# A change to a kernel

A Trainium2 kernel in raw Bass. Each change is traced through the code before it is run; then its result is given, and at the end why.

## The inputs

The reference program's inputs, by name, type and shape:

~~~text
L0_attn_hidden_states: float32 [4, 512, 512]
L0_attn_q_weight: float32 [512, 512]
L0_attn_q_scale: float32 [512]
L0_attn_k_weight: float32 [128, 512]
L0_attn_k_scale: float32 [128]
L0_attn_v_weight: float32 [128, 512]
L0_attn_v_scale: float32 [128]
L0_attn_o_weight: float32 [512, 512]
L0_attn_o_scale: float32 [512]
L0_ffn_w1: float32 [1792, 512]
L0_ffn_mean_w1: float32 [1792, 512]
L0_ffn_w2: float32 [512, 1792]
L0_ffn_mean_w2: float32 [512, 1792]
L0_ffn_w3: float32 [1792, 512]
L0_ffn_mean_w3: float32 [1792, 512]
~~~

## The kernel

This version passes the check below. Parts that the changes do not touch are left out, as marked.

~~~python
import numpy as np
import concourse.bass as bass
from concourse import mybir
from contextlib import ExitStack
FP32 = mybir.dt.float32
FP32R = mybir.dt.float32r
BF16 = mybir.dt.bfloat16
I32 = mybir.dt.int32
I8 = mybir.dt.int8
ALU = mybir.AluOpType
ACT = mybir.ActivationFunctionType
AX = mybir.AxisListType
P = 128
BATCH, SEQ, HID = 4, 512, 512
HEADS, KV_HEADS = 32, 8
HEAD_DIM = HID // HEADS
REP = HEADS // KV_HEADS
GROUPS = BATCH * KV_HEADS
INTER = 1792
KT = HID // P
TT = SEQ // P
NT = BATCH * TT
IT = INTER // P
QT, KTILE, VTILE, OT = 0, 4, 5, 6
WTILES = 10
BIT_IN = 768
EPS = 1e-5
FLT_MAX = float(np.finfo(np.float32).max)
# ... lines 29 to 33 left out
J_ORDER = (0, 2, 1, 3)
RING3 = (4, 5, 7)
ITEMS = (KTILE, QT, QT + 1, QT + 2, QT + 3, VTILE)
SLICES = KV_HEADS * TT
# ... lines 38 to 48 stand in the diff
    if not isinstance(value, int) or value > 0:
        eng.wait_ge(sem, value)
def settle(eng):
    eng.nop(nofuse=True)
Y_RING = 2
RING = 4
class Chain:
    def __init__(self, eng, sem):
        self.eng, self.sem, self.base, self.k, self.saved = eng, sem, 0, 0, 0
    def link(self, ins):
        ins.then_inc(self.sem, 1)
        self.k += 1
        self.eng.wait_ge(self.sem, self.base + self.k)
# ... lines 62 to 67 left out
def decoder_layer(nc, x, q_w, q_s, k_w, k_s, v_w, v_s, o_w, o_s, w1, m1, w2, m2, w3, m3, out):
    ctx = ExitStack()
    def sem(name):
        return ctx.enter_context(nc.semaphore(name))
    def sems(name, n):
        return [sem(f"{name}{i}") for i in range(n)]
    def region(scope):
        return lambda name, shape, dt=FP32: scope.enter_context(nc.sbuf_tensor(name, shape, dt))
    q_dram = nc.dram_tensor("q_stack", [GROUPS, REP, ROWS, SEQ], FP32, kind="Internal").ap()
    k_dram = nc.dram_tensor("k_stack", [GROUPS, ROWS, SEQ], FP32, kind="Internal").ap()
    fac_dram = nc.dram_tensor("factors", [2, WTILES, P], FP32, kind="Internal").ap()
    u_dram = nc.dram_tensor("weighted_values", [BATCH, KT, 2 * REP, 2 * HEAD_DIM, SEQ], FP32, kind="Internal").ap()
    rec_dram = nc.dram_tensor("reciprocals", [BATCH, HEADS, SEQ], FP32, kind="Internal").ap()
    x1_dram = nc.dram_tensor("residual", [NT, P, HID], FP32, kind="Internal").ap()
    keep = region(ctx)
    ident = keep("ident", [P, P])
    ident16 = keep("ident16", [P, P], BF16)
    half = keep("minus_half", [P, NT])
# ... lines 86 to 91 stand in the diff
    mid = region(until_c)
    stage = [mid(f"stage{p}", [P, 3, HID]) for p in range(RING)]
    wn, mn = stage[0::2], stage[1::2]
    v_sb = mid("v_sb", [P, GROUPS, TT, HEAD_DIM])
    dacc = mid("dacc", [P, 3, HID])
    yq = [mid(f"yq{s}", [P, SEQ]) for s in range(Y_RING)]
    q_slot = [mid(f"q_slot{s}", [P, 2, SEQ], FP32R) for s in range(4)]
    k_slot = [mid(f"k_slot{s}", [P, SEQ], FP32R) for s in range(4)]
# ... lines 100 to 102 left out
    u_sb = [mid(f"u_sb{s}", [P, SEQ]) for s in range(2)]
    with ExitStack() as scope:
        sb = region(scope)
        w_nat = sb("w_nat", [P, WTILES, HID])
        w_sgn = sb("w_sgn", [P, WTILES, HID], BF16)
    probs = [mid(f"probs{s}", [P, REP, SEQ]) for s in range(TT)]
    mid("below_late", [P, 1280])
    with ExitStack() as scope:
        sb = region(scope)
        xn = sb("xn", [P, TT, HID])
        signs = sb("signs_qkv", [P, KT, BIT_IN], FP32R)
        scl = sb("scl", [P, WTILES])
        wstat = sb("wstat", [P, 6, WTILES])
# ... lines 116 to 119 left out
        xh = sb("xh", [P, KT, SEQ], FP32R)
        xl = sb("xl", [P, KT, SEQ], FP32R)
# ... lines 122 to 126 left out
    late = region(ctx)
    wh = [late(f"wh{p}", [P, 2, HID], FP32R) for p in range(2)]
    wl = [late(f"wl{p}", [P, 2, HID], FP32R) for p in range(2)]
    dh = [late(f"dh{p}", [P, HID], FP32R) for p in range(2)]
    dl = [late(f"dl{p}", [P, HID], FP32R) for p in range(2)]
    w1T = late("w1T", [P, IT, HID])
    w3T = late("w3T", [P, IT, HID])
    w2T = late("w2T", [P, IT, HID])
    fxh = late("fxh", [P, KT, SEQ], FP32R)
    fxl = late("fxl", [P, KT, SEQ], FP32R)
    an = late("an", [P, TT, HID])
    ah = late("ah", [P, KT, SEQ], FP32R)
    al = late("al", [P, KT, SEQ], FP32R)
    x1 = late("x1", [P, TT, HID])
# ... lines 141 to 147 stand in the diff
    rstd2 = late("rstd2", [P, TT])
    with ExitStack() as scope:
        sb = region(scope)
        sb("below_sgn", [P, 2144])
        sgn = sb("sgn", [P, IT, 3, HID], I8)
    with ExitStack() as scope:
        sb = region(scope)
        gate = sb("gate", [P, SEQ])
        hh = [sb(f"hh{p}", [P, SEQ], FP32R) for p in range(2)]
        hl = [sb(f"hl{p}", [P, SEQ], FP32R) for p in range(2)]
        res = sb("res", [P, TT, HID])
    psum = ctx.enter_context(nc.psum_tensor("psum", [P, 8, 512], FP32))
    BANK = [psum[:, i, :] for i in range(8)]
    x_in = sems("x_in", BATCH)
    w_in = sems("w_in", 3)
# ... lines 163 to 168 stand in the diff
    fac_out = sem("fac_out")
    fac_in = sem("fac_in")
    facc_init = sem("facc_init")
    stat_ch = sem("stat_ch")
    rstd_ok = sem("rstd_ok")
    dve_ch = sem("dve_ch")
    xn_ok = sem("xn_ok")
    xT_ok = sem("xT_ok")
# ... lines 177 to 183 stand in the diff
    qh_ok = sem("qh_ok")
    ql_ok = sem("ql_ok")
    part_out = sems("part_out", Q_RING)
# ... lines 187 to 202 left out
    fw_in = sems("fw_in", 2)
    fd_ok = sem("fd_ok")
    fabs_ok = sem("fabs_ok")
    fsgn_ok = sem("fsgn_ok")
    facc_ok = sem("facc_ok")
# ... lines 208 to 226 left out
    dtot_ok = sem("dtot_ok")
# ... lines 228 to 241 left out
    hh_ok = sem("hh_ok")
    hl_ok = sem("hl_ok")
    d_mm = sem("d_mm")
# ... lines 245 to 251 stand in the diff
    NORM_STEP = KT + TT
    LAG = 4
    MT = KTILE + 2
    CREDIT = 4
    S_AHEAD = 14
    S_USES = GROUPS * 8
# ... lines 258 to 265 left out
    def stored(b, i):
        return STORES * ((5 * b + i) // Q_RING + 1)
    def load_group(eng, g, s, done):
        for h in range(2):
            eng.dma_start(q_slot[s][HALF * h:HALF * h + ROWS].bitcast(FP32),
                          q_dram[g, 2 * h:2 * h + 2].rearrange("j r t -> r j t")).then_inc(done, 16)
            eng.dma_start(k_slot[s][HALF * h:HALF * h + ROWS].bitcast(FP32), k_dram[g]).then_inc(done, 16)
# ... lines 273 to 296 stand in the diff
    def score_number(g, kt, j):
        return 16 * g + 4 * kt + J_ORDER.index(j)
    def ring_free(eng, user):
        n = ring_place[user] - len(RING3)
        if n < 0:
            return
        kind, *which = ring_users[n]
        if kind == "max":
            eng.wait_ge(sh_lo, which[0] + 1)
        elif kind == "score":
# ... lines 307 to 312 stand in the diff
            eng.wait_ge(oy_ok, which[0] + 1)
        else:
            eng.wait_ge(v_ok, which[0] + 1)
    @block.sync
    def _(sp):
        def load_tokens(b):
            sp.dma_start(xn[:], x[b].rearrange("(t p) c -> p t c", p=P)).then_inc(x_in[b], 16)
        def store_item(b, i):
            c = 5 * b + i
            m = ITEMS[i]
            hi, lo = q_hi[c % Q_RING][:].bitcast(FP32), q_lo[c % Q_RING][:].bitcast(FP32)
# ... lines 324 to 329 left out
            sp.dma_start(place((0, HEAD_DIM)[i == 0]), hi).then_inc(part_out[c % Q_RING], 16)
            sp.dma_start(place((HEAD_DIM, 2 * HEAD_DIM)[i == 0]), hi).then_inc(part_out[c % Q_RING], 16)
            sp.wait_ge(ql_ok, c + 1)
            sp.dma_start(place((2 * HEAD_DIM, 0)[i == 0]), lo).then_inc(part_out[c % Q_RING], 16)
        def group_stored(g):
            b, m = g // KV_HEADS, g % KV_HEADS // 2
# ... lines 336 to 342 stand in the diff
        store_item(0, 0)
        store_item(0, 1)
        sp.wait_ge(slot_init, 8 + V_SLOTS)
        for g in range(2):
            group_stored(g)
# ... lines 348 to 354 stand in the diff
            sp.wait_ge(fac_out, 16)
            sp.dma_start(fac_row[:].rearrange("p a t c -> p a (t c)"),
                         fac_dram[:, OT:].rearrange("a w p -> a (w p)").unsqueeze(0).to_broadcast([P, 2, KT * P])
                         ).then_inc(fac_in, 16)
        def load_shift(g, s):
            for part, ready in enumerate((sh_hi, sh_lo)):
                r = ROWS + part
                sp.wait_ge(ready, g + 1)
                sp.dma_start(q_slot[s][r:P:HALF].bitcast(FP32).rearrange("h j (t c) -> h (j t) c", c=P),
                             shift[s % 2][:, part, :].bitcast(FP32)).then_inc(shift_in[s], 16)
# ... lines 365 to 389 left out
        def load_reciprocals(b):
            sp.wait_ge(rec_ok, b + 1)
            settle(sp)
            sp.dma_start(rec_dram[bass.ds(b, 1)].rearrange("o h (q t) -> (o h q) t", q=TT), sums[:]).then_inc(rec_out, 16)
            sp.wait_ge(rec_out, 16 * (b + 1))
            settle(sp)
            for kt in range(KT):
                heads = rec_dram[bass.ds(b, 1), 2 * REP * kt:2 * REP * (kt + 1), :].rearrange("o h t -> (o h) t")
                sp.dma_start(al[:, kt, :].bitcast(FP32), heads.unsqueeze(1).to_broadcast([2 * REP, HEAD_DIM, SEQ])
# ... lines 399 to 410 stand in the diff
            if g < LAST_G:
                load_shift(g + 1, (s + 1) % 4)
            if g + 3 < GROUPS:
                positive(sp, t_mm, 16 * g)
# ... lines 415 to 418 left out
            if b + 1 < BATCH:
                for i in range(5):
                    if at <= ITEM_AT[i] + PRED_LAG + 3 < at + 4:
                        store_item(b + 1, i)
# ... lines 423 to 446 stand in the diff
        for g in range(GROUPS):
            sp_group(g)
        store_values(LAST_G, 3)
# ... lines 450 to 457 left out
        for p in range(2):
            sp.wait_ge(u_out[p], 16 * GROUPS // 2)
# ... lines 460 to 487 left out
        sp.wait_ge(out_done, 64 * BATCH)
    @block.gpsimd
    def _(pool):
# ... lines 491 to 495 left out
        nc.gpsimd.tensor_copy(ident16[:], ident[:]).then_inc(const_ok, 1)
        nc.gpsimd.memset(half[:], -0.5).then_inc(const_ok, 1)
        nc.gpsimd.memset(ones[:], 1.0).then_inc(const_ok, 1)
        pool.wait_ge(const_ok, 5)
        def token_factor(b):
            pool.wait_ge(stat_ch, 9 * (b + 1))
            c = slice(TT * b, TT * (b + 1))
            nc.gpsimd.tensor_tensor(rstd[:, c], ve[:, c], half[:, c], ALU.pow).then_inc(rstd_ok, 1)
# ... lines 504 to 511 left out
        nc.gpsimd.memset(dacc[:], 0.0).then_inc(facc_init, 1)
        def fill_values(g):
            nc.gpsimd.tensor_copy(v_slot[g % V_SLOTS][:, :, 0:HEAD_DIM], v_sb[:, g, :, :]).then_inc(vs_ok, 1)
        def norm_tokens(b, t):
# ... lines 516 to 519 left out
            nc.gpsimd.tensor_scalar(xn[:, t, :], xn[:, t, :], mv[:, n, 0:1], rstd[:, n:n + 1],
                                    ALU.subtract, ALU.mult).then_inc(xn_ok, 1)
# ... lines 522 to 528 left out
        def split_tokens(b, kt):
            pool.wait_ge(xe_ok, 4 * (b - 1) + kt + 1)
            if kt == 0:
                pool.wait_ge(q_mm, NI * b)
# ... lines 533 to 536 left out
            nc.gpsimd.tensor_tensor(lo, raw, hi.bitcast(FP32), ALU.subtract).then_inc(xl_ok, 1)
        def guard_item(b, i):
            n, m = NI * b + i, ITEMS[i]
            y, alt, mask = yq[n % 2][:], g_alt[n % 2][:], g_mask[n % 2][:]
            pool.wait_ge(yq_ok, n + 1)
# ... lines 542 to 546 left out
            nc.gpsimd.tensor_scalar(mask, y, wstat[:, 4, m:m + 1], 0.0, ALU.mult, ALU.is_equal).then_inc(mask_ok, 1)
        def split_item(b, i):
            c, n = 5 * b + i, NI * b + i
            pool.wait_ge(yg_ok, n + 1)
            if c >= Q_RING:
                pool.wait_ge(part_out[c % Q_RING], STORES * (c // Q_RING))
            nc.gpsimd.tensor_copy(q_hi[c % Q_RING][:], g_alt[n % 2][:]).then_inc(qh_ok, 1)
# ... lines 554 to 569 stand in the diff
                fill_values(g + 2)
            if b + 2 < BATCH and at in NORM_AT:
                norm_tokens(b + 2, NORM_AT.index(at))
            if b + 1 < BATCH:
                if SPLIT_AT <= at < SPLIT_AT + KT:
                    split_tokens(b + 1, at - SPLIT_AT)
                for i in range(NI):
                    if at == ITEM_AT[i] + GUARD_LAG:
                        guard_item(b + 1, i)
# ... lines 579 to 588 stand in the diff
        def norm_factor(b):
            pool.wait_ge(ve2_ok, b + 1)
            nc.gpsimd.tensor_tensor(rstd2[:], ve2[:], half[:, 0:TT], ALU.pow).then_inc(rstd2_ok, 1)
        norm_factor(0)
        def split_down(b, e, src, parity):
# ... lines 594 to 596 left out
            nc.gpsimd.tensor_copy(dh[parity][:], w2T[:, bass.ds(src, 1), :].rearrange("p o c -> p (o c)")
                                  ).then_inc(dh_ok, 1)
        pool.wait_ge(wT_ok, 3 * IT)
        with pool.Fori(0, BATCH - 1) as b:
# ... lines 601 to 605 left out
        with pool.Fori(0, IT // 2) as i:
            for p in range(2):
                split_down(BATCH - 1, 2 * i + p, 2 * i + p, p)
    @block.scalar
    def _(act):
# ... lines 611 to 641 stand in the diff
                act.wait_ge(part_out[i % Q_RING], STORES)
            nc.scalar.activation(q_hi[i % Q_RING][:], g_alt[i % 2][:], ACT.Copy).then_inc(qh_ok, 1)
        def values_out(b, bank):
# ... lines 645 to 658 stand in the diff
        for m in range(OT, WTILES):
            signs_out(m)
        def beside_out(user):
            kind, b, *which = user
            bank = ring_bank(user)
            if kind == "xT":
                kt = which[0]
                act.wait_ge(xT_ok, 4 * b + kt + 1)
# ... lines 667 to 673 stand in the diff
            act.wait_ge(aT_ok, 4 * b + kt + 1)
            positive(act, o_mm, 4 * b)
            nc.scalar.activation(ah[:, kt, :], an[:, kt, :], ACT.Copy).then_inc(ah_ok, 1)
        def hi_norm(b, kt):
            act.wait_ge(x2T_mm, 4 * b + kt + 1)
            positive(act, u_mm, IT * b)
# ... lines 680 to 702 stand in the diff
        def copy_u(g):
            act.wait_ge(pv_mm, 4 * g + 4)
            if g >= 2:
                act.wait_ge(u_out[g % 2], 16 * (g // 2))
            nc.scalar.activation(u_sb[g % 2][:], BANK[6], ACT.Copy).then_inc(u_ok, 1)
        for g in range(GROUPS):
            for kt in range(TT):
                act_slice(g, kt)
        copy_u(LAST_G)
        def weights_out(e):
            for k, dst in enumerate((w1T, w3T, w2T)):
                act.wait_ge(wT_mm, 3 * e + k + 1)
                nc.scalar.activation(dst[:, e, :], BANK[3 * (e % 2) + k], ACT.Copy).then_inc(wT_ok, 1)
        for p in range(2):
            act.wait_ge(u_out[p], 16 * GROUPS // 2)
# ... lines 718 to 724 left out
        def hi_gate_up(n, src, parity):
            if n is not None:
                act.wait_ge(u_mm, n - 1)
            for k, w in enumerate((w1T, w3T)):
                nc.scalar.activation(wh[parity][:, k, :], w[:, bass.ds(src, 1), :].rearrange("p o c -> p (o c)"),
                                     ACT.Copy).then_inc(wh_ok, 1)
        def act_tile(b, e, nxt, p):
# ... lines 732 to 734 left out
            nc.scalar.activation(gate[:], BANK[GATE], ACT.Silu).then_inc(silu_ok, 1)
            act.wait_ge(h_ok, CREDIT + n + 1)
            act.wait_ge(d_mm, CREDIT + n - 1)
            nc.scalar.activation(hh[p][:], gate[:], ACT.Copy).then_inc(hh_ok, 1)
# ... lines 739 to 756 left out
    def _(dve):
# ... lines 758 to 766 left out
        def token_means(b):
# ... lines 768 to 770 left out
            dve.wait_ge(stat_ch, 9 * b + 2 * TT)
            c = slice(TT * b, TT * (b + 1))
            v.tensor_scalar(ve[:, c], mv[:, c, 1], EPS, None, ALU.add).then_inc(stat_ch, 1)
# ... lines 774 to 780 stand in the diff
        def output_scales(c):
# ... lines 782 to 801 stand in the diff
            settle(dve)
            v.copy_predicated(g_alt[n % 2][:], g_mask[n % 2][:], yq[n % 2][:]).then_inc(yg_ok, 1)
        def guard(i):
            y, alt, mask, m = yq[i % 2][:], g_alt[i % 2][:], g_mask[i % 2][:], ITEMS[i]
            dve.wait_ge(yq_ok, i + 1)
# ... lines 807 to 809 left out
            v.tensor_scalar(mask, y, wstat[:, 4, m:m + 1], 0.0, ALU.mult, ALU.is_equal).then_inc(mask_ok, 1)
# ... lines 811 to 813 left out
        def lo_item(i):
            dve.wait_ge(qh_ok, i + 1)
            v.tensor_tensor(q_lo[i % Q_RING][:], g_alt[i % 2][:], q_hi[i % Q_RING][:].bitcast(FP32), ALU.subtract).then_inc(ql_ok, 1)
        for kt in range(KT):
            dve.wait_ge(xh_ok, kt + 1)
# ... lines 819 to 824 stand in the diff
            pair = psum[:, 2 * jj:2 * jj + 2, :]
            column = nmx[g % 2][:].rearrange("p (h j t) -> p h j t", h=2, j=2)[:, :, jj, q]
            v.tensor_reduce(column, pair, AX.X, ALU.max, negate=True).then_inc(s_max, 1)
        def split_shift(g):
# ... lines 829 to 831 left out
            src = BANK[ring_bank(("max", g))][0:REP * TT, 0:P]
            v.tensor_scalar(shift[g % 2][:, 0, :], src, -SHIFT_MAX, SHIFT_MAX, ALU.max, ALU.min).then_inc(sh_hi, 1)
            dve.wait_ge(sh_hi, g + 1)
            v.scalar_tensor_tensor(shift[g % 2][:, 1, :], src, -SHIFT_MAX, shift[g % 2][:, 0, :].bitcast(FP32),
                                   ALU.max, ALU.subtract).then_inc(sh_lo, 1)
        def invert_sums(b):
            dve.wait_ge(sums_in, 64 * (b + 1))
            v.reciprocal(sums[:], sums[:]).then_inc(rec_ok, 1)
# ... lines 840 to 843 left out
        def lo_attended(b, kt):
            dve.wait_ge(ah_ok, 4 * b + kt + 1)
            v.tensor_tensor(al[:, kt, :], an[:, kt, :], ah[:, kt, :].bitcast(FP32), ALU.subtract).then_inc(al_ok, 1)
# ... lines 847 to 851 left out
        def scale_output(b, t, bank):
# ... lines 853 to 855 left out
            v.tensor_tensor(oy[:], BANK[bank], row[0], ALU.mult).then_inc(oy_ok, 1)
            dve.wait_ge(oy_ok, 4 * b + t + 1)
        def guard_output(chain):
            y = oy[:]
            chain.link(v.tensor_tensor(o_alt[:], y, y, ALU.is_equal))
            chain.link(v.scalar_tensor_tensor(o_alt[:], o_alt[:], GUARD, y, ALU.mult, ALU.min))
            v.tensor_scalar(o_alt[:], o_alt[:], -GUARD, None, ALU.max)
            chain.link(v.scalar_tensor_tensor(o_mask[:], y, 0.0, row[1], ALU.mult, ALU.is_equal))
        def add_output(b, t, chain):
            settle(dve)
            chain.link(v.copy_predicated(o_alt[:], o_mask[:], oy[:]))
            if t == 0:
                dve.wait_ge(x_again, 16 * (b + 1))
            v.tensor_tensor(x1[:, t, :], x1[:, t, :], o_alt[:], ALU.add).then_inc(x1_ok, 1)
            dve.wait_ge(x1_ok, 4 * b + t + 1)
            chain.link(v.bn_stats(st2[:, t, :], x1[:, t, :]))
        def residual(b, t, chain):
            scale_output(b, t, 6 + t % 2)
            guard_output(chain)
            add_output(b, t, chain)
        def second_norm(b, chain):
            settle(dve)
            for t in range(TT):
                last = v.bn_aggr(mv2[:, t, :], st2[:, t, :])
            chain.link(last)
            v.tensor_scalar(ve2[:], mv2[:, :, 1], EPS, None, ALU.add).then_inc(ve2_ok, 1)
            dve.wait_ge(rstd2_ok, b + 1)
            dve.wait_ge(al_ok, 4 * (b + 1))
            for t in range(TT):
                v.tensor_scalar(an[:, t, :], x1[:, t, :], mv2[:, t, 0:1], rstd2[:, t:t + 1],
                                ALU.subtract, ALU.mult).then_inc(xn2_ok, 1)
# ... lines 887 to 893 stand in the diff
            v.tensor_scalar(coeff[:], BANK[MEAN_BANK][:, 0:3], 1.0 / (INTER * HID), None, ALU.mult).then_inc(coeff_ok, 1)
# ... lines 895 to 902 stand in the diff
                    maxima(n + a)
                if a == 0 and b + 2 < BATCH:
                    if STATS_AT <= at < STATS_AT + TT:
                        token_stats(b + 2, at - STATS_AT)
                    if at == AGGR_AT:
                        token_means(b + 2)
                if a == 0 and b + 1 < BATCH:
                    for i in range(NI):
                        if at == ITEM_AT[i] + PRED_LAG:
# ... lines 912 to 930 stand in the diff
                weight_means()
        for i in range(TT):
            token_stats(1, i)
# ... lines 934 to 938 left out
        for g in range(GROUPS):
            for kt in range(TT):
                dve_slice(g, kt)
        second_norm(0, c_chain)
        dve.wait_ge(coeff_ok, 1)
        dve.wait_ge(fsgn_ok, 3 * IT)
        for e in range(IT):
            slot = e % RING
            dve.wait_ge(m_in[slot], 48 * (e // RING + 1))
            for k in range(3):
                v.scalar_tensor_tensor(stage[slot][:, k, :], sgn[:, e, k, :], coeff[:, k:k + 1], stage[slot][:, k, :],
                                       ALU.mult, ALU.add).then_inc(w_ok, 1)
# ... lines 951 to 954 left out
        def lo_gate_up(done, src, parity):
            for k, w in enumerate((w1T, w3T)):
                dve.wait_ge(wh_ok, done + k + 1)
                v.tensor_tensor(wl[parity][:, k, :], w[:, bass.ds(src, 1), :].rearrange("p o c -> p (o c)"),
                                wh[parity][:, k, :].bitcast(FP32), ALU.subtract).then_inc(wl_ok, 1)
        def dve_tile(b, e, src, nxt, p):
# ... lines 961 to 963 left out
            v.tensor_tensor(gate[:], gate[:], BANK[UP], ALU.mult).then_inc(h_ok, 1)
            dve.wait_ge(hh_ok, n + 1)
            v.tensor_tensor(hl[p][:], gate[:], hh[p][:].bitcast(FP32), ALU.subtract).then_inc(hl_ok, 1)
            dve.wait_ge(dh_ok, n + 1)
            v.tensor_tensor(dl[p][:], w2T[:, bass.ds(src, 1), :].rearrange("p o c -> p (o c)"),
                            dh[p][:].bitcast(FP32), ALU.subtract).then_inc(dl_ok, 1)
            if nxt is not None:
                lo_gate_up(2 * (n + 2), nxt, p)
        def results(b):
            dve.wait_ge(d_mm, CREDIT + IT * (b + 1))
            dve.wait_ge(res_in, 16 * (b + 1))
            for t in range(TT):
                v.tensor_tensor(res[:, t, :], BANK[DOWN + t], res[:, t, :], ALU.add).then_inc(res_ok, 1)
        for p in range(2):
            lo_gate_up(2 * p, p, p)
        with dve.Fori(0, BATCH - 1) as b:
# ... lines 980 to 995 left out
            c_chain.leave(BATCH - 1)
        with dve.Fori(0, IT // 2 - 1) as i:
            for p in range(2):
                dve_tile(BATCH - 1, 2 * i + p, 2 * i + p, 2 * i + p + 2, p)
        for e in range(IT - 2, IT):
            dve_tile(BATCH - 1, e, e, None, e % 2)
        results(BATCH - 1)
    @block.tensor
    def _(pe):
        pe.nop(nofuse=True).then_inc(d_mm, CREDIT)
# ... lines 1006 to 1044 stand in the diff
        pe.wait_ge(yq_ok, NI)
        pe.wait_ge(v_ok, 1)
        pe.wait_ge(slot_init, 8 + V_SLOTS)
        def beside_in(user):
            kind, b, *which = user
            ring_free(pe, user)
            if kind == "project":
                project(0, b, ring_bank(user))
                return
            if kind == "xT":
                if which[0] == 0:
                    pe.wait_ge(xn_ok, TT * (b + 1))
                transpose_tokens(b, which[0], ring_bank(user))
# ... lines 1058 to 1064 stand in the diff
            g, q, jj = nn // 8, nn % 8 // 2, nn % 2
            s = g % 4
            if nn % 8 == 0:
                pe.wait_ge(slot_in[s], SLOT_LOADS * (g // 4 + 1))
            positive(pe, s_max, nn - 1)
            for h in (1, 0):
                rows = slice(HALF * h, HALF * h + ROWS)
                last = mm(BANK[2 * jj + h], q_slot[s][rows, jj, q * P:(q + 1) * P], k_slot[s][rows, :], start=True, stop=True)
            last.then_inc(s_mm, 1)
        def transpose_maxima(g):
            pe.wait_ge(s_max, 8 * g + 8)
            ring_free(pe, ("max", g))
            tr(BANK[ring_bank(("max", g))][0:REP * TT, 0:P], nmx[g % 2][:], ident[:]).then_inc(mT_ok, 1)
        def shifted_scores(g, kt, j):
            s = g % 4
            if kt == 0 and j == 0:
                pe.wait_ge(shift_in[s], 32 * (g // 4 + 1))
            ring_free(pe, ("score", g, kt, j))
            h, jj = divmod(j, 2)
            rows = slice(HALF * h, HALF * h + SHIFTED)
            mm(BANK[ring_bank(("score", g, kt, j))], k_slot[s][rows, kt * P:(kt + 1) * P], q_slot[s][rows, jj, :],
               start=True, stop=True).then_inc(t_mm, 1)
        def weigh_values(g, kt):
# ... lines 1088 to 1091 left out
            for j in range(REP):
                last = mm(psum[32 * j:32 * j + 32, 6, :], v_slot[g % V_SLOTS][:, kt, :], probs[kt][:, j, :],
                          start=(kt == 0), stop=(kt == TT - 1))
            last.then_inc(pv_mm, 1)
        def project(b, t, bank):
# ... lines 1097 to 1101 left out
            for kt in range(KT):
                mm(BANK[bank], ah[:, kt, t * P:(t + 1) * P], signs_o[:, kt, :], start=(kt == 0), stop=False)
                last = mm(BANK[bank], al[:, kt, t * P:(t + 1) * P], signs_o[:, kt, :],
                          start=False, stop=(kt == KT - 1))
            last.then_inc(o_mm, 1)
        def transpose_norm(b, kt):
# ... lines 1108 to 1114 left out
                    pe.wait_ge((silu_ok, h_ok)[kt - 2], CREDIT + IT * b)
            for t in range(TT):
                last = tr(BANK[norm_bank(b, kt)][:, t * P:(t + 1) * P], an[:, t, kt * P:(kt + 1) * P], ident[:])
            last.then_inc(x2T_mm, 1)
# ... lines 1119 to 1138 stand in the diff
                mm(BANK[MEAN_BANK][:, 0:3], ones[:], dtot[:], start=True, stop=True).then_inc(ctot_mm, 1)
        for nn in range(S_AHEAD):
            scores(nn)
            if nn == 8:
                transpose_maxima(0)
        for g in range(GROUPS):
# ... lines 1145 to 1147 left out
        pe.wait_ge(u_ok, GROUPS)
        for e in range(IT):
            for k in range(3):
# ... lines 1151 to 1155 left out
                for t in range(TT):
                    last = tr(BANK[3 * (e % 2) + k][:, t * P:(t + 1) * P], stage[e % RING][:, k, t * P:(t + 1) * P], ident[:])
                last.then_inc(wT_mm, 1)
# ... lines 1159 to 1167 left out
        def gate_up(n, p, start=None):
            for k, (bank, used, done) in enumerate(((GATE, silu_ok, g_mm), (UP, h_ok, u_mm))):
                pe.wait_ge(wl_ok, 2 * n + k + 1)
                pe.wait_ge(used, CREDIT + n)
                for kt in range(KT):
                    c = slice(kt * P, (kt + 1) * P)
                    last = three(BANK[bank], wh[p][:, k, c], wl[p][:, k, c], fxh[:, kt, :], fxl[:, kt, :],
                                 kt == 0, kt == KT - 1)
                last.then_inc(done, 1)
        def down(n, p, first, final):
            pe.wait_ge(dl_ok, n + 1)
            pe.wait_ge(hl_ok, CREDIT + n + 1)
            for t in range(TT):
                c = slice(t * P, (t + 1) * P)
                last = three(BANK[DOWN + t], hh[p][:, c], hl[p][:, c], dh[p][:], dl[p][:], first, final)
            last.then_inc(d_mm, 1)
# ... lines 1184 to 1197 left out
        pe.wait_ge(fxl_ok, 4 * BATCH)
        gate_up(n, 0)
        gate_up(n + 1, 1)
        pe.wait_ge(res_ok, CREDIT + 4 * (BATCH - 1))
# ... lines 1202 to 1212 left out
def kernel(**inputs):
# ... lines 1214 to 1219 left out
    for name in _INS:
        a = _np.ascontiguousarray(inputs[name])
        arrays[f"in_{name}_dram"] = a
        args.append(nc.dram_tensor(f"in_{name}_dram", a.shape, _mybir.dt.from_np(a.dtype), kind="ExternalInput").ap())
    for i, (shape, dtype) in enumerate(_OUTS):
        dt = _mybir.dt.from_np(_np.dtype(dtype))
        args.append(nc.dram_tensor(f"out_{i}_dram", shape, dt, kind="ExternalOutput").ap())
# ... lines 1227 to 1229 left out
~~~

## The check

Each version is built for the chip and then run in the instruction-level simulator with its race detector on. The run must end, and the outputs must be finite and agree with the reference within bounds. A version can fail by a data race, a semaphore race, a deadlock, NaN or inf, wrong values, a read of memory that it has not written, or a refusal by the build. The simulator fills memory that was never written with NaN and refuses most reads of bytes that still belong to an earlier tile.

## Change 1, to the kernel above

~~~diff
--- before.py
+++ after.py
@@ -38,11 +38,13 @@
 XT_AT, SPLIT_AT, STATS_AT, AGGR_AT = 0, 1, 12, 16
 NORM_AT = (24, 26, 28, 30)
 ITEM_AT = tuple(5 + 3 * i for i in range(len(ITEMS)))
-GUARD_LAG, PRED_LAG = 1, 3
-VT_AT = 24
-INVERT_AT, ATTENDED_AT, PROJECT_AT, PROJECT_EVERY = 4, 10, 16, 4
-DIFF_AT = tuple(range(1, 112, 8))
-SIGN_LAG, ABS_LAG, SUM_LAG = 2, 5, 8
+GUARD_LAG, PRED_LAG = 2, 4
+VT_AT = 26
+INVERT_AT, ATTENDED_AT = 27, 4
+PROJECT_AT = (11, 16, 20, 26)
+HSEQ = SEQ // 2
+DIFF_AT = tuple(range(5, 112, 8))
+SIGN_LAG, ABS_LAG, SUM_LAG = 2, 5, 6
 Q_RING = 3
 V_SLOTS = 3
 def positive(eng, sem, value):
@@ -86,6 +88,7 @@
     ones = keep("ones", [P, P])
     signs_o = keep("signs_o", [P, KT, HID], FP32R)
     fac_row = keep("fac_row", [P, 2, KT, P])
+    sums = keep("sums", [P, P])
     dtot = keep("dtot", [P, 3])
     coeff = keep("coeff", [P, 3])
     until_c = ExitStack()
@@ -141,7 +144,6 @@
     oy = late("oy", [P, SEQ])
     o_mask = late("o_mask", [P, SEQ], I32)
     o_alt = late("o_alt", [P, SEQ])
-    sums = late("sums", [P, P])
     st2 = late("st2", [P, TT, 6])
     mv2 = late("mv2", [P, TT, 2])
     ve2 = late("ve2", [P, TT])
@@ -163,6 +165,7 @@
     scl_in = sem("scl_in")
     const_ok = sem("const_ok")
     wstat_ok = sem("wstat_ok")
+    oscale_ok = sem("oscale_ok")
     sgn_ok = sem("sgn_ok")
     sgnT_ok = sem("sgnT_ok")
     signs_ok = sem("signs_ok")
@@ -177,7 +180,9 @@
     xe_ok = sem("xe_ok")
     xh_ok = sem("xh_ok")
     xl_ok = sem("xl_ok")
+    q0_mm = sem("q0_mm")
     q_mm = sem("q_mm")
+    y0_ok = sem("y0_ok")
     yq_ok = sem("yq_ok")
     mask_ok = sem("mask_ok")
     yg_ok = sem("yg_ok")
@@ -245,7 +250,10 @@
     res_in = sem("res_in")
     res_ok = sem("res_ok")
     out_done = sem("out_done")
-    WEIGHT_SETS = ((QT, 4), (KTILE, 2), (OT, 4))
+    WEIGHT_SETS = ((KTILE, 2), (QT, 4), (OT, 4))
+    SIGN_ORDER = (KTILE, VTILE, QT, QT + 1, QT + 2, QT + 3, OT, OT + 1, OT + 2, OT + 3)
+    SIGN_BANK = (6, 7)
+    VT_BANK = 4
     NI = len(ITEMS)
     LAST_G = GROUPS - 1
     GATE, UP, DOWN = 0, 1, 2
@@ -273,24 +281,24 @@
     def beside(g, kt):
         b, at = g // KV_HEADS + 1, 4 * (g % KV_HEADS) + kt
         if b == BATCH:
-            t = (at - PROJECT_AT) // PROJECT_EVERY
-            return ("project", t) if at in range(PROJECT_AT, SLICES, PROJECT_EVERY) else None
+            return ("project", PROJECT_AT.index(at)) if at in PROJECT_AT else None
         if XT_AT <= at < XT_AT + KT:
             return "xT", b, at - XT_AT
-        if at in ITEM_AT:
-            return "item", b, ITEM_AT.index(at)
+        for i in range(len(ITEMS)):
+            if 0 <= at - ITEM_AT[i] < 2:
+                return "item", b, i, at - ITEM_AT[i]
         if at == VT_AT:
             return "vT", b
         return None
     ring_users = [("max", 0)]
     for g in range(GROUPS):
         for kt in range(TT):
-            ring_users += [("score", g, kt, j) for j in J_ORDER[:3]]
+            ring_users += [("score", g, kt, j) for j in J_ORDER[:2]]
+            if beside(g, kt):
+                ring_users.append(beside(g, kt))
+            ring_users += [("score", g, kt, j) for j in J_ORDER[2:]]
             if kt == 1 and g < LAST_G:
                 ring_users.append(("max", g + 1))
-            if beside(g, kt):
-                ring_users.append(beside(g, kt))
-            ring_users.append(("score", g, kt, J_ORDER[3]))
     ring_place = {user: n for n, user in enumerate(ring_users)}
     def ring_bank(user):
         return RING3[ring_place[user] % len(RING3)]
@@ -307,6 +315,8 @@
             eng.wait_ge(exp_ok, score_number(*which) + 1)
         elif kind == "xT":
             eng.wait_ge(xe_ok, 4 * (which[0] - 1) + which[1] + 1)
+        elif kind == "item" and which[2] == 0:
+            eng.wait_ge(y0_ok, NI * (which[0] - 1) + which[1] + 1)
         elif kind == "item":
             eng.wait_ge(yq_ok, NI * which[0] + which[1] + 1)
         elif kind == "project":
@@ -336,7 +346,7 @@
             for i in (0, 1 + m):
                 sp.wait_ge(part_out[(5 * b + i) % Q_RING], stored(b, i))
         load_tokens(0)
-        sp.wait_ge(w_in[1], 32)
+        sp.wait_ge(w_in[1], 16)
         sp.dma_start(w_nat[:, OT:, :], o_w.rearrange("(t p) c -> p t c", p=P)).then_inc(w_in[2], 16)
         sp.wait_ge(xT_ok, KT)
         load_tokens(1)
@@ -348,7 +358,7 @@
             load_group(sp, g, g, slot_in[g])
         store_item(0, 2)
         def load_factors():
-            sp.wait_ge(wstat_ok, 5)
+            sp.wait_ge(oscale_ok, 2)
             sp.dma_start(fac_dram.rearrange("a w p -> p a w"), wstat[:, 3:5, :],
                          allow_slow_non_contiguous=True).then_inc(fac_out, 16)
         def spread_factors():
@@ -399,12 +409,10 @@
                              ).then_inc(an_in, 16)
         def load_difference(e):
             if e >= 2:
-                sp.wait_ge(facc_ok, e - 1)
+                sp.wait_ge(facc_ok, 3 * (e - 1))
                 sp.wait_ge(fsgn_ok, 3 * (e - 1))
             load_tile(e, wn[e % 2], (w1, w3, w2), fw_in[e % 2])
             load_tile(e, mn[e % 2], (m1, m3, m2), fw_in[e % 2])
-        for e in range(2):
-            load_difference(e)
         def sp_group(g):
             b, at = divmod(4 * g, SLICES)
             s = g % 4
@@ -423,24 +431,28 @@
             if b + 2 < BATCH and at == XT_AT + 4:
                 sp.wait_ge(xl_ok, KT * (b + 2))
                 load_tokens(b + 2)
+            if g < 2:
+                load_difference(g)
             for e in range(2, IT):
-                if 4 * g - 2 < DIFF_AT[e - 2] + SUM_LAG + 1 <= 4 * g + 2:
+                if 4 * g - 2 < DIFF_AT[e - 2] + SUM_LAG + 3 <= 4 * g + 2:
                     load_difference(e)
             if g == 3:
                 load_factors()
             if g == 5:
                 spread_factors()
-            if b == BATCH - 1 and at == 0:
+            if b == BATCH - 2 and at == SLICES - 12:
                 for p in range(2):
                     sp.wait_ge(u_out[p], 16 * KV_HEADS // 2)
                 load_sums(0)
+            if b == BATCH - 2 and at == SLICES - 4:
                 sp.wait_ge(v_ok, BATCH)
+                for i in range(2, 5):
+                    sp.wait_ge(part_out[(5 * (BATCH - 1) + i) % Q_RING], stored(BATCH - 1, i))
                 load_batch(0)
-            if b == BATCH - 1 and at == 4:
                 load_reciprocals(0)
             if g >= GROUPS - 2:
                 if g == GROUPS - 2:
-                    sp.wait_ge(facc_ok, IT)
+                    sp.wait_ge(facc_ok, 3 * IT)
                     sp.wait_ge(fsgn_ok, 3 * IT)
                 for e in range(2 * (s - 2), 2 * (s - 1)):
                     load_tile(e, stage[e], (m1, m3, m2), m_in[e])
@@ -554,16 +566,17 @@
             pool.wait_ge(qh_ok, c + 1)
             nc.gpsimd.tensor_tensor(q_lo[c % Q_RING][:], g_alt[n % 2][:], q_hi[c % Q_RING][:].bitcast(FP32), ALU.subtract
                                     ).then_inc(ql_ok, 1)
-        def difference(e):
-            pool.wait_ge(fw_in[e % 2], 96 * (e // 2 + 1))
-            nc.gpsimd.tensor_tensor(wn[e % 2][:], wn[e % 2][:], mn[e % 2][:], ALU.subtract).then_inc(fd_ok, 1)
-        def add_magnitude(e):
-            pool.wait_ge(fabs_ok, 3 * (e + 1))
-            positive(pool, facc_ok, e)
-            nc.gpsimd.tensor_tensor(dacc[:], dacc[:], mn[e % 2][:], ALU.add).then_inc(facc_ok, 1)
+        def difference(e, k):
+            if k == 0:
+                pool.wait_ge(fw_in[e % 2], 96 * (e // 2 + 1))
+            nc.gpsimd.tensor_tensor(wn[e % 2][:, k, :], wn[e % 2][:, k, :], mn[e % 2][:, k, :], ALU.subtract).then_inc(fd_ok, 1)
+        def add_magnitude(e, k):
+            pool.wait_ge(fabs_ok, 3 * e + k + 1)
+            positive(pool, facc_ok, 3 * e + k - 2)
+            nc.gpsimd.tensor_tensor(dacc[:, k, :], dacc[:, k, :], mn[e % 2][:, k, :], ALU.add).then_inc(facc_ok, 1)
         def pool_slice(g, kt):
             b, at = g // KV_HEADS, 4 * (g % KV_HEADS) + kt
-            if kt == 2 and g + 2 < GROUPS:
+            if kt == 3 and g + 2 < GROUPS:
                 positive(pool, pv_mm, 4 * g)
                 if (g + 2) % KV_HEADS == 0:
                     pool.wait_ge(v_ok, (g + 2) // KV_HEADS + 1)
@@ -579,10 +592,10 @@
                     if at == ITEM_AT[i] + PRED_LAG and i < 5:
                         split_item(b + 1, i)
             for e in range(IT):
-                if 4 * g + kt == DIFF_AT[e]:
-                    difference(e)
-                if 4 * g + kt == DIFF_AT[e] + SUM_LAG:
-                    add_magnitude(e)
+                if 0 <= 4 * g + kt - DIFF_AT[e] < 3:
+                    difference(e, 4 * g + kt - DIFF_AT[e])
+                if 0 <= 4 * g + kt - DIFF_AT[e] - SUM_LAG < 3:
+                    add_magnitude(e, 4 * g + kt - DIFF_AT[e] - SUM_LAG)
         for g in range(GROUPS):
             for kt in range(TT):
                 pool_slice(g, kt)
@@ -611,31 +624,30 @@
         act.nop(nofuse=True).then_inc(silu_ok, CREDIT)
         def load_weight(src, t0, tiles, done):
             act.dma_start(w_nat[:, t0:t0 + tiles, :], src.rearrange("(t p) c -> p t c", p=P)).then_inc(done, 16)
-        load_weight(k_w, KTILE, 1, w_in[1])
-        load_weight(q_w, QT, 4, w_in[0])
-        load_weight(v_w, VTILE, 1, w_in[1])
+        load_weight(k_w, KTILE, 1, w_in[0])
+        load_weight(v_w, VTILE, 1, w_in[0])
+        load_weight(q_w, QT, 4, w_in[1])
         for src, t0, tiles in ((q_s, QT, 4), (k_s, KTILE, 1), (v_s, VTILE, 1), (o_s, OT, 4)):
             act.dma_start(scl[:, t0:t0 + tiles], src.rearrange("(t p) -> p t", p=P),
                           allow_slow_non_contiguous=True).then_inc(scl_in, 16)
         def sign_tile(m):
             nc.scalar.activation(w_sgn[:, m, :], w_nat[:, m, :], ACT.Sign, scale=wstat[:, 2, m:m + 1]).then_inc(sgn_ok, 1)
         def signs_out(m):
-            act.wait_ge(sgnT_ok, m + 1)
+            n = SIGN_ORDER.index(m)
+            act.wait_ge(sgnT_ok, n + 1)
             dst = signs[:, :, m * P:(m + 1) * P] if m < OT else signs_o[:, :, (m - OT) * P:(m - OT + 1) * P]
-            src = BANK[m % 4].bitcast(BF16)[:, 0:HID].rearrange("p (t c) -> p t c", c=P)
+            src = BANK[SIGN_BANK[n % 2]].bitcast(BF16)[:, 0:HID].rearrange("p (t c) -> p t c", c=P)
             nc.scalar.activation(dst, src, ACT.Copy).then_inc(signs_ok, 1)
-        for n, (t0, tiles) in enumerate(WEIGHT_SETS[:2]):
-            act.wait_ge(wstat_ok, n + 1)
-            for m in range(t0, t0 + tiles):
-                sign_tile(m)
-            for m in range(t0, t0 + tiles):
-                signs_out(m)
-        act.wait_ge(wstat_ok, 4)
-        def scale_item(b, i, bank):
+        def scale_item(b, i, bank, half=None):
             n = NI * b + i
-            act.wait_ge(q_mm, n + 1)
+            c = slice(0, SEQ) if half is None else slice(HSEQ * half, HSEQ * (half + 1))
+            if half == 0:
+                act.wait_ge(q0_mm, NI * (b - 1) + i + 1)
+            else:
+                act.wait_ge(q_mm, n + 1)
             positive(act, yg_ok, n + 1 - Y_RING)
-            nc.scalar.activation(yq[n % 2][:], BANK[bank], ACT.Copy, scale=wstat[:, 3, ITEMS[i]:ITEMS[i] + 1]).then_inc(yq_ok, 1)
+            nc.scalar.activation(yq[n % 2][:, c], BANK[bank][:, c], ACT.Copy, scale=wstat[:, 3, ITEMS[i]:ITEMS[i] + 1]
+                                 ).then_inc(y0_ok if half == 0 else yq_ok, 1)
         def hi_item(i):
             act.wait_ge(yg_ok, i + 1)
             if i >= Q_RING:
@@ -645,14 +657,31 @@
             act.wait_ge(vT_mm, b + 1)
             nc.scalar.activation(v_sb[:, KV_HEADS * b:KV_HEADS * (b + 1), :, :],
                                  BANK[bank].rearrange("p (t h d) -> p h t d", t=TT, d=HEAD_DIM), ACT.Copy).then_inc(v_ok, 1)
+        act.wait_ge(wstat_ok, 1)
+        for m in (KTILE, VTILE):
+            sign_tile(m)
+        for m in (KTILE, VTILE):
+            signs_out(m)
         for kt in range(KT):
             act.wait_ge(xT_ok, kt + 1)
             nc.scalar.activation(xh[:, kt, :], BANK[kt], ACT.Copy).then_inc(xh_ok, 1)
-        for i in range(NI):
-            scale_item(0, i, 4 + i % 3)
-            if i > 0:
+        act.wait_ge(wstat_ok, 2)
+        for m in (QT, QT + 1):
+            sign_tile(m)
+        signs_out(QT)
+        act.wait_ge(oscale_ok, 1)
+        scale_item(0, 0, 4)
+        signs_out(QT + 1)
+        for m in (QT + 2, QT + 3):
+            sign_tile(m)
+        hi_item(0)
+        for m in (QT + 2, QT + 3):
+            signs_out(m)
+        for i in range(1, NI):
+            scale_item(0, i, 4 + i % 2)
+            if i > 1:
                 hi_item(i - 1)
-        values_out(0, 7)
+        values_out(0, VT_BANK)
         act.wait_ge(wstat_ok, 3)
         for m in range(OT, WTILES):
             sign_tile(m)
@@ -667,7 +696,7 @@
                 nc.scalar.activation(xn[:, :, kt * P:(kt + 1) * P], BANK[bank].rearrange("p (t c) -> p t c", c=P),
                                      ACT.Copy).then_inc(xe_ok, 1)
             elif kind == "item":
-                scale_item(b, which[0], bank)
+                scale_item(b, which[0], bank, which[1])
             elif kind == "vT":
                 values_out(b, bank)
         def hi_attended(b, kt):
@@ -680,23 +709,22 @@
             nc.scalar.activation(fxh[:, kt, :], BANK[norm_bank(b, kt)], ACT.Copy).then_inc(fxh_ok, 1)
         def act_slice(g, kt):
             for j in J_ORDER:
-                if j == J_ORDER[3]:
-                    if kt == 0 and g > 0:
-                        copy_u(g - 1)
-                    if beside(g, kt):
-                        beside_out(beside(g, kt))
+                if j == J_ORDER[2] and beside(g, kt):
+                    beside_out(beside(g, kt))
                 act.wait_ge(t_mm, score_number(g, kt, j) + 1)
                 if j == 0:
                     positive(act, pv_mm, 4 * g + kt - 3)
                 nc.scalar.activation(probs[kt][:, j, :], BANK[ring_bank(("score", g, kt, j))], ACT.Exp,
                                      scale=HEAD_DIM ** -0.5).then_inc(exp_ok, 1)
+            if kt == 0 and g > 0:
+                copy_u(g - 1)
             k = 4 * g + kt - SLICES * (BATCH - 1) - ATTENDED_AT - 1
             if 0 <= k < KT:
                 hi_attended(0, k)
             for e in range(IT):
                 k = 4 * g + kt - DIFF_AT[e] - SIGN_LAG
                 if 0 <= k < 3:
-                    act.wait_ge(fd_ok, e + 1)
+                    act.wait_ge(fd_ok, 3 * e + k + 1)
                     nc.scalar.activation(sgn[:, e, k, :], wn[e % 2][:, k, :], ACT.Sign).then_inc(fsgn_ok, 1)
                 if 3 <= k < 6:
                     nc.scalar.activation(mn[e % 2][:, k - 3, :], wn[e % 2][:, k - 3, :], ACT.Abs).then_inc(fabs_ok, 1)
@@ -774,7 +802,7 @@
         def weight_scales(n):
             t0, tiles = WEIGHT_SETS[n]
             c = slice(t0, t0 + tiles)
-            dve.wait_ge(w_in[n], (16, 32, 16)[n])
+            dve.wait_ge(w_in[n], (32, 16, 16)[n])
             chain.link(v.tensor_reduce(wstat[:, 0, c], w_nat[:, c, :], AX.X, ALU.add, apply_absolute_value=True))
             chain.link(v.tensor_scalar(wstat[:, 1, c], wstat[:, 0, c], 1.0 / HID, 1e-8, ALU.mult, ALU.max))
             v.reciprocal(wstat[:, 2, c], wstat[:, 1, c]).then_inc(wstat_ok, 1)
@@ -782,20 +810,18 @@
             chain.link(v.tensor_tensor(wstat[:, 5, c], wstat[:, 1, c], scl[:, c], ALU.mult))
             chain.link(v.tensor_scalar(wstat[:, 0, c], wstat[:, 5, c], 0.0, 0.0, ALU.mult, ALU.is_equal))
             v.tensor_scalar(wstat[:, 4, c], wstat[:, 0, c], -1.0, 1.0, ALU.mult, ALU.add)
-            v.tensor_scalar(wstat[:, 3, c], wstat[:, 5, c], -FLT_MAX, FLT_MAX, ALU.max, ALU.min).then_inc(wstat_ok, 1)
+            v.tensor_scalar(wstat[:, 3, c], wstat[:, 5, c], -FLT_MAX, FLT_MAX, ALU.max, ALU.min).then_inc(oscale_ok, 1)
         for t in range(TT):
             token_stats(0, t)
         token_means(0)
         weight_scales(0)
-        weight_scales(1)
         dve.wait_ge(rstd_ok, 1)
         for t in range(TT):
             v.tensor_scalar(xn[:, t, :], xn[:, t, :], mv[:, t, 0:1], rstd[:, t:t + 1], ALU.subtract, ALU.mult).then_inc(xn_ok, 1)
-        weight_scales(2)
+        weight_scales(1)
         dve.wait_ge(scl_in, 64)
         output_scales(slice(0, OT))
-        output_scales(slice(OT, WTILES))
-        dve.wait_ge(wstat_ok, 5)
+        dve.wait_ge(oscale_ok, 1)
         def select_item(b, i):
             n = NI * b + i
             dve.wait_ge(mask_ok, 2 * n + 2)
@@ -819,6 +845,8 @@
             v.tensor_tensor(xl[:, kt, :], BANK[kt], xh[:, kt, :].bitcast(FP32), ALU.subtract).then_inc(xl_ok, 1)
         for i in range(NI):
             guard(i)
+        weight_scales(2)
+        output_scales(slice(OT, WTILES))
         def maxima(nn):
             g, q, jj = nn // 8, nn % 8 // 2, nn % 2
             dve.wait_ge(s_mm, nn + 1)
@@ -887,7 +915,7 @@
         per_batch = TT * 5 + 1
         c_chain = Chain(dve, c_ch)
         def weight_totals():
-            dve.wait_ge(facc_ok, IT)
+            dve.wait_ge(facc_ok, 3 * IT)
             v.tensor_reduce(dtot[:], dacc[:], AX.X, ALU.add).then_inc(dtot_ok, 1)
         def weight_means():
             dve.wait_ge(ctot_mm, 1)
@@ -895,8 +923,8 @@
         def dve_slice(g, kt):
             b, at = g // KV_HEADS, 4 * (g % KV_HEADS) + kt
             n = 8 * g + 2 * kt + S_AHEAD
-            if b == BATCH - 1 and at > PROJECT_AT and at % PROJECT_EVERY == PROJECT_AT % PROJECT_EVERY + 1:
-                t = (at - PROJECT_AT) // PROJECT_EVERY
+            if b == BATCH - 1 and at - 1 in PROJECT_AT:
+                t = PROJECT_AT.index(at - 1)
                 scale_output(0, t, ring_bank(("project", t)))
             for a in range(2):
                 if n + a < S_USES:
@@ -912,19 +940,17 @@
                             select_item(b + 1, i)
             if kt == 1 and g < LAST_G:
                 split_shift(g + 1)
+            if b == BATCH - 2 and at == INVERT_AT:
+                invert_sums(0)
             if b == BATCH - 1:
-                if at == INVERT_AT:
-                    invert_sums(0)
                 if ATTENDED_AT <= at < ATTENDED_AT + KT:
                     attended(0, at - ATTENDED_AT)
                 if ATTENDED_AT + 2 <= at < ATTENDED_AT + 2 + KT:
                     lo_attended(0, at - ATTENDED_AT - 2)
-                if PROJECT_AT <= at:
-                    t, part = divmod(at - PROJECT_AT, PROJECT_EVERY)
-                    if part == 2:
-                        guard_output(c_chain)
-                    if part == 3:
-                        add_output(0, t, c_chain)
+                if at - 2 in PROJECT_AT:
+                    guard_output(c_chain)
+                if at - 3 in PROJECT_AT:
+                    add_output(0, PROJECT_AT.index(at - 3), c_chain)
             if 4 * g + kt == TOTALS_SLICE:
                 weight_totals()
             if 4 * g + kt == COEFF_SLICE:
@@ -1006,39 +1032,51 @@
         mm, tr = nc.tensor.matmul, nc.tensor.transpose
         pe.wait_ge(const_ok, 5)
         def transpose_signs(m):
-            pe.wait_ge(sgn_ok, m + 1)
-            positive(pe, signs_ok, m - 3)
+            n = SIGN_ORDER.index(m)
+            pe.wait_ge(sgn_ok, n + 1)
+            positive(pe, signs_ok, n - 1)
             for kt in range(KT):
-                last = tr(BANK[m % 4].bitcast(BF16)[:, kt * P:(kt + 1) * P], w_sgn[:, m, kt * P:(kt + 1) * P], ident16[:])
+                last = tr(BANK[SIGN_BANK[n % 2]].bitcast(BF16)[:, kt * P:(kt + 1) * P], w_sgn[:, m, kt * P:(kt + 1) * P], ident16[:])
             last.then_inc(sgnT_ok, 1)
         def transpose_tokens(b, kt, bank):
             for t in range(TT):
                 last = tr(BANK[bank][:, t * P:(t + 1) * P], xn[:, t, kt * P:(kt + 1) * P], ident[:])
             last.then_inc(xT_ok, 1)
-        def project_item(b, i, bank):
+        def project_item(b, i, bank, half=None):
             m = ITEMS[i]
             w = slice(m * P, (m + 1) * P)
+            c = slice(0, SEQ) if half is None else slice(HSEQ * half, HSEQ * (half + 1))
             for kt in range(KT):
-                mm(BANK[bank], signs[:, kt, w], xh[:, kt, :], start=(kt == 0), stop=False)
-                last = mm(BANK[bank], signs[:, kt, w], xl[:, kt, :], start=False, stop=(kt == KT - 1))
-            last.then_inc(q_mm, 1)
+                mm(BANK[bank][:, c], signs[:, kt, w], xh[:, kt, c], start=(kt == 0), stop=False)
+                last = mm(BANK[bank][:, c], signs[:, kt, w], xl[:, kt, c], start=False, stop=(kt == KT - 1))
+            last.then_inc(q0_mm if half == 0 else q_mm, 1)
         def transpose_values_in(b, bank):
             n = NI * (b + 1)
             pe.wait_ge(yg_ok, n)
             for t in range(TT):
                 last = tr(BANK[bank][:, t * P:(t + 1) * P], g_alt[(n - 1) % 2][:, t * P:(t + 1) * P], ident[:])
             last.then_inc(vT_mm, 1)
-        for m in range(OT):
+        def first_item(i):
+            positive(pe, yq_ok, i - 1)
+            project_item(0, i, 4 + i % 2)
+        for m in (KTILE, VTILE):
             transpose_signs(m)
-        pe.wait_ge(signs_ok, OT)
         pe.wait_ge(xn_ok, TT)
         for kt in range(KT):
             transpose_tokens(0, kt, kt)
+        pe.wait_ge(signs_ok, 1)
         pe.wait_ge(xl_ok, KT)
-        for i in range(NI):
-            positive(pe, yq_ok, i - 2)
-            project_item(0, i, 4 + i % 3)
-        transpose_values_in(0, 7)
+        first_item(0)
+        for m in (QT, QT + 1):
+            transpose_signs(m)
+        pe.wait_ge(signs_ok, 3)
+        first_item(1)
+        for m in (QT + 2, QT + 3):
+            transpose_signs(m)
+        pe.wait_ge(signs_ok, OT)
+        for i in range(2, NI):
+            first_item(i)
+        transpose_values_in(0, VT_BANK)
         for m in range(OT, WTILES):
             transpose_signs(m)
         pe.wait_ge(signs_ok, WTILES)
@@ -1058,7 +1096,7 @@
             elif kind == "item":
                 if which[0] == 0:
                     pe.wait_ge(xl_ok, KT * (b + 1))
-                project_item(b, which[0], ring_bank(user))
+                project_item(b, which[0], ring_bank(user), which[1])
             else:
                 transpose_values_in(b, ring_bank(user))
         def scores(nn):
@@ -1119,20 +1157,21 @@
         def pe_slice(g, kt):
             n = 8 * g + 2 * kt + S_AHEAD
             shifted_scores(g, kt, J_ORDER[0])
+            shifted_scores(g, kt, J_ORDER[1])
             if n < S_USES:
                 scores(n)
+            if beside(g, kt):
+                beside_in(beside(g, kt))
+            if n < S_USES:
                 scores(n + 1)
-            shifted_scores(g, kt, J_ORDER[1])
             shifted_scores(g, kt, J_ORDER[2])
+            shifted_scores(g, kt, J_ORDER[3])
             if kt > 0:
                 weigh_values(g, kt - 1)
             elif g > 0:
                 weigh_values(g - 1, TT - 1)
             if kt == 1 and g < LAST_G:
                 transpose_maxima(g + 1)
-            if beside(g, kt):
-                beside_in(beside(g, kt))
-            shifted_scores(g, kt, J_ORDER[3])
             if 4 * g + kt == MEANS_SLICE:
                 pe.wait_ge(dtot_ok, 1)
                 pe.wait_ge(s_max, S_USES)
~~~

### Trace

1. The diff in order.
   - Constants: guard and select lags become 2 and 4, vT goes to slice 26, PROJECT_AT becomes (11,16,20,26), DIFF_AT starts at 5.
   - `sums` moves from late to keep.
   - New semaphores are oscale_ok, q0_mm and y0_ok.
   - Start-up: a new weight order, sign banks 6 and 7, items in banks 4 and 5, vT in bank 4.
   - Ring: the order becomes s0, s1, beside, s2, s3, max; items are halved over two uses.
   - SP: differences load inside the groups; batch 0 sums, values and reciprocals come during batch index 2.
   - Pool: difference and magnitude go per k.
   - ACT and DVE: `copy_u` moves to slice end, and the last weight set comes after the guards.

2. Does the start-up order deadlock?
   - PE: K and V signs, tokens, item 0, QT and QT+1, item 1, QT+2 and QT+3, the rest.
   - ACT: K and V signs, four xh copies, `wait_ge(wstat_ok, 2)`, signs QT and QT+1, `signs_out(QT)`, scale 0, `signs_out(QT+1)`, signs QT+2 and QT+3, hi 0, `signs_out` of both, scale 1.
   - DVE makes wstat_ok 2 and oscale_ok 1 before its xl loop, which needs only xh_ok.
   - sgnT_ok 3 follows item 0, which needs xl_ok 4 and signs_ok 1; both precede it.
   - hi 0 needs yg_ok 1, from guard 0, which needs yq_ok 1 from scale 0.
   - sgnT_ok 5 follows item 1, whose bank 5 is new. No cycle exists.

3. Are the start-up banks free?
   - Sign n waits `signs_ok, n - 1`, so n-2 has left its bank: n=2 waits 1, n=9 waits 8.
   - Both sgn_ok and signs_ok follow SIGN_ORDER.
   - Item i waits yq_ok i-1, so item 4 waits 3 and item 2 has left bank 4.
   - vT reuses bank 4 after yg_ok 6. The ring's first use of bank 4 comes after v_ok 1; bank 5 after yq_ok 6; bank 7 after signs_ok 10.
   - The Trainium skill makes two engines on one bank and quadrant a collision. These waits separate them.

4. Who writes wstat before it is read?
   - Set 0 is columns 4 and 5, with w_in[0] at 32 from two DMAs; set 1 is q, at 16.
   - `output_scales(slice(0, OT))` follows both, and ACT waits oscale_ok 1 before reading row 3.
   - The OT signs wait wstat_ok 3, and `load_factors` waits oscale_ok 2. The counts of three and two match the producers.

5. Halved items. For b=1, i=0: slice 5 does columns 0 to 255 and gives q0_mm 1, y0_ok 1; slice 6 gives q_mm 7, yq_ok 7.
   - `ring_free` uses `NI * (b-1) + i + 1` for half 0 and `NI * b + i + 1` for half 1. For b=3, i=5 these are 18 and 24, as produced.
   - Each half has its own bank, so one `start` cannot clear the other's bits.
   - The guard at +2 waits yq_ok, incremented by the second half on strict-FIFO ACT. Select is at +4.
   - The last select is at 24, vT is at 26, and fill at 27 waits v_ok. Item n waits yg_ok n-1, selected two slices before it.

6. Does the three-bank ring block itself? PE issues s0, s1, scores, beside, scores, s2, s3, weigh, max, in the listed order; ACT drains exp 0, exp 1, beside, exp 2, exp 3.
   - A project user has next slice's s0 three places later. s0 waits oy_ok, from `scale_output` at the start of DVE's next slice, before its maxima. DVE gets there on scores PE has issued.
   - A project in a kt=1 slice would put max three places after it, and DVE's `split_shift` would wait on that max. PROJECT_AT modulo 4 is 3, 0, 0, 2, so this does not arise. Items in kt=1 slices are drained by ACT.
   - `copy_u` at slice end waits for weigh(g-1,3), which PE does after four scores that ACT's exps have already passed.

7. Difference pipeline.
   - fd_ok is 3e+k+1 on both sides. `positive(pool, facc_ok, 3 * e + k - 2)` covers the same k of e-1.
   - SP loads e after facc_ok 3(e-1): for e=2, DIFF_AT[0]+9=14 selects g=3, and the third add is slice 13. For e=13, 102 selects g=25.
   - DIFF_AT still has 14 entries, the last 109, so the last add is at 117.

8. Can `weight_totals` hang on that later add? The last Abs is at the end of ACT slice 116.
   - If DVE stopped at 114, PE in slice 116 would need s_max 245 with 244 present, and the pair would lock.
   - At 115, 246 are present and PE finishes 116; at 116 likewise.
   - TOTALS_SLICE lies in left-out lines. MEANS_SLICE needs all 256 maxima, whose last is at slice 120. No printed line puts totals at 114, so this is residual risk only.

9. Are the batch 0 loads too early for memory that late shares with mid?
   - Late offsets in bytes: an 126976, ah 135168, al 143360, x1 151552, oy 159744. Visible mid sizes put signs, wstat, xh, xl and probably the q rings beneath these.
   - At SLICES-4 SP waits `v_ok, BATCH`, so all projections and guards have ended. It then waits part_out for batch 3's i=2,3,4, slots 2, 0, 1, which covers every ring slot.
   - `store_item(3, 4)` is issued at at=24, before this. DVE's later writes follow the SP loads.
   - `load_sums` runs at at=20 into `sums`, now in keep and so unaliased. `invert_sums` at 27 waits sums_in; SP's reciprocal load waits rec_ok.
   - SP at g=23 has already passed load_shift(24), needing DVE slice 93, after 91. No cycle follows.

10. Does the move of `sums` shift sgn into live mid memory? Keep grows by 512 bytes and late loses 512 before sgn, so sgn stays while mid rises 512.
    - Relative to the late base, sgn starts at about 165888+160+8576=174624.
    - Mid with plausible sizes for the left-out tensors ends near 171.5 thousand, about 3 KiB below. Those sizes are left out, so this is an estimate. The late top does not move.

11. Output tail. Attended is at slices 4 to 7, hi one later, lo at 6 to 9, first project at 11. DVE scales at 12, 17, 21, 27 and adds at 14, 19, 23, 29. Single oy and o_alt are finished before the next scale, and the chain still has 21 links.

12. Weighing: no fault follows from the printed lines. The riskiest new access is the early load into an and al over mid buffers, closed by `sp.wait_ge(v_ok, BATCH)` with the three part_out waits. A hang at an unseen TOTALS_SLICE and the sgn margin remain as smaller doubts. The forecast is a pass.

Verdict before the run: it passes the check (chance of passing: 75 in 100).

### Result

The version passed the check. It also gave the right result on a Trainium2 chip.

## Why change 1 passed

A near version failed with a data race:

~~~text
RaceCondition: Single-core race (core 0)
READ(dacc) without proper synchronization with prior op WRITE(dacc) which is Pool instruction #241, but this READ is only synchronized with Pool instructions through #239.
Prior Instruction I-1427 :  PL TensorTensor wait:S[facc_ok]>=37 out=[dt.float32@dacc_set:[[1536, 128], [1, 512]]] in=[dt.float32@dacc_set:[[1536, 128], [1, 512]], dt.float32@stage3_set:[[1536, 128], [1, 512]]] op=AluOpType.add  update:S[facc_ok]++1
Current Instruction I-4462 : DVE TensorReduce wait:S[facc_ok]>=14 out=[dt.float32@dtot_set:[[3, 128], [1, 3]]] in=[dt.float32@dacc_set:[[1536, 128], [512, 3], [1, 512]]] op=AluOpType.add axis=AxisListType.X  update:S[dtot_ok]++1
~~~

From that version to this one:

~~~diff
--- before.py
+++ after.py
@@ -916,5 +916,5 @@
         c_chain = Chain(dve, c_ch)
         def weight_totals():
-            dve.wait_ge(facc_ok, IT)
+            dve.wait_ge(facc_ok, 3 * IT)
             v.tensor_reduce(dtot[:], dacc[:], AX.X, ALU.add).then_inc(dtot_ok, 1)
         def weight_means():
~~~

`weight_totals` could most easily have broken. Change 1 splits each magnitude sum: `add_magnitude(e, k)` now does `.then_inc(facc_ok, 1)` three times per tile, so IT = 14 tiles give 42 increments. DVE's `v.tensor_reduce(dtot[:], dacc[:], AX.X, ALU.add)` reads all three planes of `dacc`, and `dve.wait_ge(facc_ok, 3 * IT)` makes it wait for the forty-second.

The near version differs only there and waits for 14, which is already reached at tile 4, k = 1. The message shows `wait:S[facc_ok]>=14` on I-4462. I-1427 waits for 37, which `3 * e + k - 2` gives for e = 13, k = 0; the adds of k = 1 and k = 2 come later still. DVE is ordered only through Pool #239, while I-1427 is #241. Which other edges carry the order as far as #239 is not printed.

The rule comes from the code and the message: a wait on one semaphore that stands for all the work a producer counts on that semaphore must count every increment of it. The other `facc_ok` waits were rescaled as well, `3 * (e - 1)` and `3 * IT` on SP and `3 * e + k - 2` on Pool.

The trace in hindsight. The forecast was right, but no step tests the near version's fault: step 7 counts SP's and Pool's `facc_ok` waits, and step 8 asks only whether `weight_totals` hangs; neither weighs its `3 * IT` against the 42 adds.

Step 5 is false: "Each half has its own bank". For items at slices 5 and 17 (kt = 1) the max user makes the halves six ring places apart, and 6 modulo 3 is 0: one bank. The max user between them waits for `y0_ok` in `ring_free`, so half 0 has left first.

Step 8 rested on the unprinted TOTALS_SLICE and step 10 on guessed sizes. The pass settles the hang and the sgn margin for this build.

To carry over. When one semaphore increment per tile becomes one per slice of a tile, recount every wait on that semaphore on every engine, above all the final reader's wait for the whole sum.
